# A change to a kernel

A Trainium2 kernel in raw Bass. Each change is traced through the code before it is run; then its result is given, and at the end why.

## The inputs

From the reference program:

~~~python
kernel_name = 'mk_flamingo_gated_d1_seqx_r2_3cc987'
~~~

The reference program's inputs, by name, type and shape:

~~~text
x: float32 [8, 512, 1024]
ctx_2048: float32 [8, 512, 1024]
g_xattn: float32 [1]
g_ffn: float32 [1]
L0_xattn_time_decay: float32 [1024]
L0_xattn_time_first: float32 [1024]
L0_ffn_w1: float32 [4096, 1024]
L0_ffn_b1: float32 [4096]
L0_ffn_w2: float32 [1024, 4096]
L0_ffn_b2: float32 [1024]
~~~

## The kernel

This version passes the check below. Parts that the changes do not touch are left out, as marked.

~~~python
import concourse.bass as bass
from concourse import mybir
from contextlib import ExitStack
F32 = mybir.dt.float32
BF16 = mybir.dt.bfloat16
ALU = mybir.AluOpType
ACT = mybir.ActivationFunctionType
AX = mybir.AxisListType.X
RMAX = bass.bass_isa.ReduceOp.max
class Chain:
    def __init__(self, eng, sem):
        self.eng, self.sem, self.base, self.n = eng, sem, 0, 0
    def __call__(self, ins):
        ins.then_inc(self.sem, 1)
        self.n += 1
        self.eng.wait_ge(self.sem, self.base + self.n)
    def enter(self, per_turn, turn):
        self.start = self.base + self.n
        self.base, self.n, self.per = self.start + per_turn * turn, 0, per_turn
    def leave(self, turns):
        assert self.n == self.per, (self.n, self.per)
        self.base, self.n = self.start + self.per * turns, 0
class Lagged(Chain):
    synced = 0
    def slot(self):
        if self.n - 1 > self.synced:
            self.eng.wait_ge(self.sem, self.base + self.n - 1)
        return self.n % 2
    def count(self, ins):
        ins.then_inc(self.sem, 1)
        self.n += 1
    def sync(self):
        self.eng.wait_ge(self.sem, self.base + self.n)
        self.synced = self.n
    def enter(self, per_turn, turn):
        super().enter(per_turn, turn)
        self.synced = 0
    def leave(self, turns):
        super().leave(turns)
        self.synced = 0
def ge(eng, sem, value):
    if not isinstance(value, int) or value > 0:
        eng.wait_ge(sem, value)
def flamingo_wkv_ffn(nc, x, ctx, g_xattn, g_ffn, time_decay, time_first, w1, b1, w2, b2, out):
    NB, T, D = x.shape
    I = w1.shape[0]
    P = 128
    NT = T // P
    NC = D // P
    NI = I // P
    HALF = D // 2
    CH = NC // 2
    NTB = NB
    G0 = 4
    NQ = NI // G0
    GT = 1024
    NG = NB * T // GT
    TB2 = 256
    NB2 = NB * T // TB2
    QMAX, QEPS, LNEPS = 127.0, 1e-8, 1e-5
    MAGIC = 12582912.0
    SHIFT, UCAP = 40.0, 87.0
    h_dram = nc.dram_tensor("h_spill", (NB2, P, NI, TB2), F32).ap()
    x2_dram = nc.dram_tensor("x2_spill", (NB, T, D), F32).ap()
    sw2_dram = nc.dram_tensor("sw2_row", (NC, P), F32).ap()
    def batch_view(t, b):
        return t[bass.ds(b, 1)].rearrange("o (t p) c -> p (o t) c", p=P)
    with ExitStack() as es:
        def sb(name, shape, dt):
            return es.enter_context(nc.sbuf_tensor(name, shape, dt))
        def sem(name):
            return es.enter_context(nc.semaphore(name))
        XS = NT * D
        A_W = 16384
        arena = sb("arena", [P, A_W + NB * XS], F32)
        def words(at, n):
            return arena[:, at:at + n]
        def x_at(b):
            return arena[:, bass.ds(A_W + b * XS, XS)].rearrange("p (t c) -> p t c", t=NT)
        V = [words(i * 2048, 2048).rearrange("p (t c) -> p t c", t=NT) for i in range(4)]
        EK = [words(8192 + i * 2048, 2048).rearrange("p (t c) -> p t c", t=NT) for i in range(2)]
        S_W = T + 2
        STATE = words(12288, 2 * S_W).rearrange("p (a s) -> p a s", a=2)
        ND = [words(13320 + i * 1024, 1024).rearrange("p (a s) -> p a s", a=2) for i in range(2)]
        Z = words(15368, T)
        def xqT(tb):
            return arena[:, bass.ds(tb * 2048, 2048)].bitcast(BF16).rearrange("p (c s) -> p c s", c=NC)
        HQ = [words(i * 4096, 4096).bitcast(BF16).rearrange("p (i s) -> p i s", i=NI) for i in range(2)]
        W1F0 = [words(i * D, D) for i in range(G0)]
        W1B0 = [words(8192 + i * 512, 512).bitcast(BF16) for i in range(G0)]
        X = [A_W + b * XS for b in range(NB)]
        ROWS = words(X[6] + 2048, P)
        W2T = words(X[0], 4 * XS).bitcast(BF16).rearrange("p (i h) -> p i h", i=NI)
        W1F = [words(X[4] + i * D, D) for i in range(2)]
        W1B = [words(X[4] + 2048 + i * 512, 512).bitcast(BF16) for i in range(2)]
        W1S = [words(a, 512).bitcast(BF16).rearrange("p (c i) -> p c i", c=NC)
               for a in (X[4] + 3072, X[4] + 3584, X[6], X[6] + 512)]
        W2F = words(X[5], I)
        HF = [words(X[4] + i * 2048, 2048) for i in range(4)]
        W2B = [words(X[6] + 1024 + i * 512, 512).bitcast(BF16) for i in range(2)]
        SROW = words(X[6] + 2048, D)
        BROW = words(X[6] + 3072, D)
        HST = [words(X[7] + i * GT, GT) for i in range(4)]
        X2B = [words(X[7] + i * D, D) for i in range(2)]
        T2B = [words(X[7] + (2 + i) * D, D) for i in range(2)]
        def h_ramp(tb):
            return arena[:, bass.ds(A_W - 2048 + tb * XS, 2048)].rearrange("p (i s) -> p i s", i=G0)
        w1T0 = sb("w1T0", [P, G0, NC, P], BF16)
        qb = sb("qb", [P, 2, D], BF16)
        identf = sb("identf", [P, P], F32)
        identb = sb("identb", [P, P], BF16)
        hmax = sb("hmax", [P, G0 * NTB + (NI - G0) * NG], F32)
        nm, ss, lv, rstd, rt, kb = (sb(n, [P, 2 * NT], F32) for n in
                                        ("nm", "ss", "lv", "rstd", "rt", "kb"))
        bns = sb("bns", [P, NT, 12], F32)
        bnm = sb("bnm", [P, NT, 2], F32)
        NTT = NB * NT
        nm2, ss2, mx2, rs2, tq2, qs, qo = (sb(n, [P, NTT], F32) for n in
                                           ("nm2", "ss2", "mx2", "rs2", "tq2", "qs", "qo"))
        cols = sb("cols", [P, 2 * NC + NI], F32)
        td, tf_, b1c = cols[:, 0:NC], cols[:, NC:2 * NC], cols[:, 2 * NC:2 * NC + NI]
        am1, sw1, iw1, sc1 = (sb(n, [P, 2 * G0], F32) for n in ("am1", "sw1", "iw1", "sc1"))
        am2, sw2 = (sb(n, [P, NC], F32) for n in ("am2", "sw2"))
        dec, eu, lsc, lbi = (sb(n, [P, NC], F32) for n in ("dec", "eu", "lsc", "lbi"))
        one = sb("one", [P, 24], F32)
        g2, tg = one[:, 0:2], one[:, 2:4]
        eps_c, magic_c = one[:, 4:5], one[:, 5:6]
        amr, ams, y0, y1, y2c, isx, sx = (one[:, i:i + 1] for i in range(6, 13))
        hmr, hms, sh, ish, tsh, iw2 = (one[:, i:i + 1] for i in range(13, 19))
        psum = es.enter_context(nc.psum_tensor("psum", [P, 8, 512], F32))
        def bank(k):
            return psum[:, k, :]
        def bank_t(k):
            return psum[:, k, :].bitcast(BF16).rearrange("p (c i) -> p c i", c=NC)
        SQ = psum[:, 6:8, :]
        SQ_LAST = (SQ, psum[:, 4:6, :])
        ident_f, ident_ok = sem("ident_f"), sem("ident_ok")
        const_ld, rows_zero, rows_T, w1a_ld = sem("const_ld"), sem("rows_zero"), sem("rows_T"), sem("w1a_ld")
        g_ld = sem("g_ld")
        x0_ld = [sem(f"x0_ld{t}") for t in range(NT)]
        x_ld = [sem(f"x_ld{i}") for i in range(2)]
        v_ld = [sem(f"v_ld{i}") for i in range(4)]
        tanh_ok, memset_ok, const_dve, const_ok = sem("tanh_ok"), sem("memset_ok"), sem("const_dve"), sem("const_ok")
        w1a_inv, w1a_b, w1a_t, w1_ready = sem("w1a_inv"), sem("w1a_b"), sem("w1a_t"), sem("w1_ready")
        bn_ready, x_r0, x_coef = sem("bn_ready"), sem("x_r0"), sem("x_coef")
        ek_ready, ekv_ready, ekv_dve = sem("ek_ready"), sem("ekv_ready"), sem("ekv_dve")
        bn2_ready = sem("bn2_ready")
        kv_T, scans, nd_ready, recip, y_ready, y_T, z_ready, x2_dve, x2_pool = (
            sem(n) for n in ("kv_T", "scans", "nd_ready", "recip", "y_ready", "y_T", "z_ready", "x2_dve", "x2_pool"))
        x2_sq, x2_max = sem("x2_sq"), sem("x2_max")
        x2_st, x2_st7 = sem("x2_st"), sem("x2_st7")
        v2_ready, r2_ready, am_ready, amr_ready, ylog_ready, q_coef = (
            sem(n) for n in ("v2_ready", "r2_ready", "am_ready", "amr_ready", "ylog_ready", "q_coef"))
        xn_ready, qb_ready, xq_T, xq_ready = (sem(n) for n in ("xn_ready", "qb_ready", "xq_T", "xq_ready"))
        mm1, gelu, h_max = sem("mm1"), sem("gelu"), sem("h_max")
        h_st = [sem(f"h_st{i}") for i in range(4)]
        w1_ld = [sem(f"w1_ld{i}") for i in range(2)]
        w1_inv, w1_b, w1_T = sem("w1_inv"), sem("w1_b"), sem("w1_T")
        w2_ld = sem("w2_ld")
        w2_inv, w2_b, w2_T, w2_ready = (sem(n) for n in ("w2_inv", "w2_b", "w2_T", "w2_ready"))
        sw2_st, srow_ld, brow_ld = sem("sw2_st"), sem("srow_ld"), sem("brow_ld")
        hm_ready, hmr_ready, h_coef, srow_ok, brow_ok = (
            sem(n) for n in ("hm_ready", "hmr_ready", "h_coef", "srow_ok", "brow_ok"))
        hf_ld = [sem(f"hf_ld{i}") for i in range(4)]
        hn_ready, hq_ready, mm2 = (sem(n) for n in ("hn_ready", "hq_ready", "mm2"))
        x2b_ld = [sem(f"x2b_ld{i}") for i in range(2)]
        x2b_ok, o_ready = sem("x2b_ok"), sem("o_ready")
        o_st = [sem(f"o_st{i}") for i in range(2)]
        dve_own, act_own = sem("dve_own"), sem("act_own")
        act_stat, pool_own = sem("act_stat"), sem("pool_own")
        act_steps, pool_steps, dve_steps = sem("act_steps"), sem("pool_steps"), sem("dve_steps")
        RAMP_GELU = G0 * NTB
        LAST = NB - 1
        EKV_DVE = (2, 3)
        SHARED = (1, 5, 6)
        def dve_chunks(b, c):
            return (NC - len(SHARED)) * b + c + 1 - sum(m <= c for m in SHARED)
        def pool_chunks(b, c):
            return len(SHARED) * b + sum(m <= c for m in SHARED)
        def wait_x2(eng, b, c):
            eng.wait_ge(x2_dve, dve_chunks(b, c))
            eng.wait_ge(x2_pool, pool_chunks(b, c))
        X_BN = {0: (0, 1), 1: (2,), 2: (3,)}
        X2_SUM, X2_SQUARE = {2: (0, 1), 3: (2,), 6: (3,)}, {3: 0, 4: 1, 5: 2, 6: 3}
        AHEAD = 2 * NT
        with nc.Block() as block:
            @block.sync
            def _(sp):
                def load_x(b, par):
                    sp.dma_start(x_at(b), batch_view(x, b)).then_inc(x_ld[par], 16)
                    load_v(b, par)
                def load_v(b, par):
                    for hf in range(2):
                        sp.dma_start(V[2 * par + hf], batch_view(ctx, b)[:, :, hf * HALF:(hf + 1) * HALF]
                                     ).then_inc(v_ld[2 * par + hf], 16)
                def load_x0(t):
                    sp.dma_start(x_at(0)[:, t, :], x[0, t * P:(t + 1) * P, :]).then_inc(x0_ld[t], 16)
                load_x0(0)
                for i, g in enumerate((g_xattn, g_ffn)):
                    sp.dma_start(g2[:, i:i + 1], g.rearrange("(a n) -> a n", a=1).to_broadcast([P, 1])
                                 ).then_inc(g_ld, 16)
                for t in range(1, NT):
                    load_x0(t)
                sp.wait_ge(rows_zero, 1)
                sp.dma_start(ROWS[0:NC, :], time_decay.rearrange("(c p) -> c p", p=P)).then_inc(const_ld, 16)
                sp.dma_start(ROWS[NC:2 * NC, :], time_first.rearrange("(c p) -> c p", p=P)).then_inc(const_ld, 16)
                sp.dma_start(ROWS[2 * NC:2 * NC + NI, :], b1.rearrange("(i p) -> i p", p=P)).then_inc(const_ld, 16)
                load_v(0, 0)
                load_x(1, 1)
                def store_x2(b, done):
                    wait_x2(sp, b, NC - 1)
                    sp.dma_start(batch_view(x2_dram, b), x_at(b)).then_inc(done, 16)
                def next_load(b, par):
                    sp.wait_ge(kv_T, NC * (b + 1))
                    load_x(b + 2, par)
                next_load(0, 0)
                with sp.Fori(0, 2) as it:
                    for k in range(2):
                        b = 2 * it + 1 + k
                        store_x2(b - 1, x2_st)
                        next_load(b, (1 + k) % 2)
                store_x2(4, x2_st)
                next_load(5, 1)
                store_x2(5, x2_st)
                sp.wait_ge(kv_T, NC * LAST)
                for i in range(G0):
                    sp.dma_start(W1F0[i], w1[i * P:(i + 1) * P, :]).then_inc(w1a_ld, 16)
                store_x2(6, x2_st)
                store_x2(7, x2_st7)
                def store_ramp(tb, k):
                    sp.wait_ge(gelu, G0 * (tb + 1))
                    for i in range(G0):
                        sp.dma_start(h_dram[bass.ds(2 * tb, 2), :, i, :].rearrange("t p s -> p t s"),
                                     h_ramp(tb)[:, i, :].rearrange("p (t s) -> p t s", t=2)
                                     ).then_inc(h_st[k], 16)
                for tb in range(NTB - 1):
                    store_ramp(tb, tb % 4)
                    if tb == 4:
                        for m in (4, 5):
                            sp.dma_start(W1F[m % 2], w1[m * P:(m + 1) * P, :]).then_inc(w1_ld[m % 2], 16)
                sp.wait_ge(w1_b, 1)
                sp.dma_start(W1F[0], w1[6 * P:7 * P, :]).then_inc(w1_ld[0], 16)
                sp.wait_ge(h_st[2], 2 * 16 * G0)
                sp.wait_ge(h_max, G0 * (NTB - 1))
                sp.dma_start(W2F, w2[0:P, :]).then_inc(w2_ld, 16)
                store_ramp(7, 3)
                def turn_dma(q, jj, last):
                    j = G0 * q + jj
                    if not last or jj == 0:
                        sp.wait_ge(w1_b, j - 2)
                        sp.dma_start(W1F[(jj + 3) % 2], w1[bass.ds((j + 3) * P, P), :]
                                     ).then_inc(w1_ld[(jj + 3) % 2], 16)
                    for tg in range(NG):
                        g = NG * (j - G0) + tg
                        sp.wait_ge(gelu, RAMP_GELU + g + 1)
                        sp.dma_start(h_dram[4 * tg:4 * tg + 4, :, bass.ds(j, 1), :].rearrange("t p o s -> p t (o s)"),
                                     HST[tg].rearrange("p (t s) -> p t s", t=4)).then_inc(h_st[tg], 16)
                        if tg == 2 and jj == (1 if last else 3):
                            sp.wait_ge(w2_b, 4 * q)
                            sp.dma_start(W2F, w2[bass.ds(q * P, P), :]).then_inc(w2_ld, 16)
                        if last and jj == G0 - 1 and tg == 1:
                            sp.wait_ge(w2_inv, NC)
                            sp.dma_start(sw2_dram.rearrange("c p -> p c"), sw2[:, :],
                                         allow_slow_non_contiguous=True).then_inc(sw2_st, 16)
                            for s in h_st:
                                sp.wait_ge(s, 2 * 16 * G0 + 16 * (NI - 8 - G0))
                            sp.wait_ge(w1_T, NI - G0)
                            sp.wait_ge(mm1, RAMP_GELU + NG * (NI - 2 - G0))
                            load_h_part(0, 0)
                            load_h_part(0, 1)
                        if last and jj == G0 - 1 and tg == 2:
                            sp.wait_ge(w2_b, 4 * NC)
                            load_h_part(0, 2)
                def load_h_part(B, k):
                    sp.dma_start(HF[k].rearrange("p (i s) -> p i s", i=8),
                                 h_dram[bass.ds(B, 1), :, 8 * k:8 * k + 8, :].rearrange("o p i s -> p (o i) s")
                                 ).then_inc(hf_ld[k], 16)
                with sp.Fori(1, NQ - 1) as q:
                    for jj in range(G0):
                        turn_dma(q, jj, False)
                sp.wait_ge(h_st[3], 2 * 16 * G0)
                sp.wait_ge(h_max, G0 * NTB)
                sp.dma_start(BROW, b2.rearrange("(a n) -> a n", a=1).to_broadcast([P, D])
                             ).then_inc(brow_ld, 16)
                for jj in range(G0):
                    turn_dma(NQ - 1, jj, True)
                for s in h_st:
                    sp.wait_ge(s, 2 * 16 * G0 + 16 * (NI - G0))
                load_h_part(0, 3)
                sp.wait_ge(sw2_st, 16)
                sp.dma_start(SROW, sw2_dram.rearrange("(a c) p -> a (c p)", a=1).to_broadcast([P, D])
                             ).then_inc(srow_ld, 16)
                sp.wait_ge(x2_st, 16 * 7)
                sp.wait_ge(x2_st7, 16)
                sp.wait_ge(h_max, RAMP_GELU + NG * (NI - G0))
                def load_h(B):
                    for k in range(4):
                        sp.wait_ge(hq_ready, 4 * (B - 1) + k + 1)
                        load_h_part(B, k)
                def x2_rows(t, B):
                    return t.rearrange("b s c -> (b s) c")[bass.ds(B * TB2, TB2), :]
                def load_x2(B, tt):
                    if not isinstance(B, int) or B > 0:
                        sp.wait_ge(o_st[tt], 16 * B)
                    sp.dma_start(X2B[tt], x2_rows(x2_dram, B)[tt * P:(tt + 1) * P, :]).then_inc(x2b_ld[tt], 16)
                def store_o(B, tt):
                    sp.wait_ge(o_ready, 2 * B + tt + 1)
                    sp.dma_start(x2_rows(out, B)[tt * P:(tt + 1) * P, :], X2B[tt]).then_inc(o_st[tt], 16)
                for tt in range(2):
                    load_x2(0, tt)
                load_h(1)
                with sp.Fori(1, NB2 - 1) as B:
                    load_h(B + 1)
                    for tt in range(2):
                        store_o(B - 1, tt)
                        load_x2(B, tt)
                for tt in range(2):
                    store_o(NB2 - 2, tt)
                    load_x2(NB2 - 1, tt)
                for tt in range(2):
                    store_o(NB2 - 1, tt)
                for tt in range(2):
                    sp.wait_ge(o_st[tt], 16 * NB2)
            @block.gpsimd
            def _(pool):
                nc.gpsimd.memset(ROWS, 0.0).then_inc(rows_zero, 1)
                nc.gpsimd.memset(identf[:, :], 0.0).then_inc(ident_f, 1)
                pool.wait_ge(ident_f, 1)
                nc.gpsimd.affine_select(out=identf[:, :], in_=identf[:, :], compare_op=ALU.not_equal, fill=1.0,
                                        base=0, pattern=[[-1, P]], channel_multiplier=1).then_inc(ident_f, 1)
# ... lines 331 to 333 left out
                def round_weights(dst, src, inv, done):
                    own(nc.gpsimd.tensor_scalar(src, src, inv, MAGIC, ALU.mult, ALU.add))
                    pool.sem_inc(pool_steps, 1)
                    nc.gpsimd.tensor_scalar(dst, src, 1.0, -MAGIC, ALU.mult, ALU.add).then_inc(done, 1)
                def link(ins):
                    own(ins)
                    pool.sem_inc(pool_steps, 1)
                def x_coefs(b, par):
                    c = slice(NT * par, NT * par + NT)
                    r_, v_, t_ = rstd[:, c], rt[:, c], lv[:, c]
                    pool.wait_ge(x_r0, b + 1)
                    pool.sem_inc(pool_steps, 1)
                    link(nc.gpsimd.tensor_scalar(v_, ss[:, c], 1.0 / D, LNEPS, ALU.mult, ALU.add))
                    link(nc.gpsimd.tensor_tensor(t_, r_, r_, ALU.mult))
                    link(nc.gpsimd.tensor_tensor(t_, t_, v_, ALU.mult))
                    link(nc.gpsimd.tensor_scalar(t_, t_, -0.5, 1.5, ALU.mult, ALU.add))
                    link(nc.gpsimd.tensor_tensor(r_, r_, t_, ALU.mult))
                    link(nc.gpsimd.tensor_tensor(kb[:, c], nm[:, c], r_, ALU.mult))
                    nc.gpsimd.tensor_scalar(kb[:, c], kb[:, c], 1.0, -SHIFT, ALU.mult, ALU.add).then_inc(x_coef, 1)
                POOL_LINKS = 6
                def ekv(b, gen, par, hf, tiles):
                    pool.wait_ge(v_ld[2 * par + hf], 16 * gen)
                    for t in tiles:
                        pool.wait_ge(ek_ready, NC * b + NT * hf + t + 1)
                        v = V[2 * par + hf][:, t, :]
                        nc.gpsimd.tensor_tensor(v, v, EK[hf][:, t, :], ALU.mult).then_inc(ekv_ready, 1)
                def divide(n, s):
                    pool.wait_ge(recip, n + 1)
                    nd = ND[s % 2]
                    nc.gpsimd.tensor_tensor(nd[:, 0, :], nd[:, 0, :], nd[:, 1, :], ALU.mult).then_inc(y_ready, 1)
                def residual(b, c):
                    pool.wait_ge(z_ready, pool_chunks(b, c))
                    pool.sem_inc(pool_steps, 1)
                    xs = x_at(b)[:, :, c * P:(c + 1) * P]
                    nc.gpsimd.tensor_tensor(xs, xs, Z.rearrange("p (t c) -> p t c", t=NT), ALU.add
                                            ).then_inc(x2_pool, 1)
                def batch(b, gen, gen_next, par, last):
                    for s in range(NC):
                        if s >= 2 and s - 2 in SHARED:
                            residual(b, s - 2)
                        elif s + NC - 2 in SHARED and not (isinstance(b, int) and b == 0):
                            residual(b - 1, s + NC - 2)
                        if s < 2:
# ... lines 377 to 381 left out
                        divide(NC * b + s, s)
                        if s == 3 and not last:
                            x_coefs(b + 1, 1 - par)
                        if last and s >= CH:
                            i = s - CH
                            pool.wait_ge(w1a_inv, i + 1)
                            pool.wait_ge(kv_T, NC * LAST + CH)
                            round_weights(W1B0[i], W1F0[i], iw1[:, i:i + 1], w1a_b)
                x_coefs(0, 0)
                ekv(0, 1, 0, 0, (0, 1))
                batch(0, 1, 1, 0, False)
                with pool.Fori(0, (NB - 2) // 2) as it:
                    own.enter(2 * POOL_LINKS, it)
                    batch(2 * it + 1, it + 1, it + 2, 1, False)
                    batch(2 * it + 2, it + 2, it + 2, 0, False)
                own.leave((NB - 2) // 2)
                batch(LAST, NB // 2, None, 1, True)
                for c in (NC - 2, NC - 1):
                    if c in SHARED:
                        residual(LAST, c)
                pool.wait_ge(am_ready, 1)
                nc.gpsimd.partition_all_reduce(ams, amr, P, RMAX).then_inc(amr_ready, 1)
                def round_w1(m, slot, k):
                    pool.wait_ge(w1_inv, m + 1)
                    ge(pool, w1_T, m - 1)
                    pool.sem_inc(pool_steps, 1)
                    round_weights(W1B[slot], W1F[slot], iw1[:, G0 + k:G0 + k + 1], w1_b)
                def round_w2(u, r, slot, k):
                    pool.wait_ge(w2_inv, r + 1)
                    ge(pool, w2_T, u - 1)
                    pool.sem_inc(pool_steps, 1)
                    round_weights(W2B[slot], W2F[:, k * D:(k + 1) * D], iw2, w2_b)
                pool.wait_ge(h_st[1], 2 * 16 * G0)
                pool.wait_ge(h_max, 6 * G0)
                round_w1(0, 0, 0)
                round_w1(1, 1, 1)
                def turn_pool(q, jj, last):
                    if not last or jj < 2:
                        round_w1(G0 * (q - 1) + jj + 2, jj % 2, (jj + 2) % G0)
                    if last:
                        for u in (2 * jj, 2 * jj + 1):
                            round_w2(G0 * (q - 1) + u, q - 1 + u // 4, u % 2, u % 4)
                    else:
                        round_w2(G0 * (q - 1) + jj, q - 1, jj % 2, jj)
                for jj in range(G0):
                    turn_pool(1, jj, False)
                with pool.Fori(2, NQ - 1) as q:
                    own.enter(2 * G0, q - 2)
                    for jj in range(G0):
                        turn_pool(q, jj, False)
                own.leave(NQ - 3)
                for jj in range(G0):
                    turn_pool(NQ - 1, jj, True)
                pool.wait_ge(hm_ready, 1)
                nc.gpsimd.partition_all_reduce(hms, hmr, P, RMAX).then_inc(hmr_ready, 1)
                def add_bias(B, tt):
                    pool.wait_ge(x2b_ld[tt], 16 * (B + 1))
                    nc.gpsimd.tensor_tensor(X2B[tt], X2B[tt], BROW, ALU.add).then_inc(x2b_ok, 1)
                pool.wait_ge(brow_ok, 1)
                with pool.Fori(0, NB2) as B:
                    for tt in range(2):
                        add_bias(B, tt)
            @block.scalar
            def _(act):
                own = Chain(act, act_own)
                stat = Lagged(act, act_stat)
                def apart():
                    act.sem_inc(act_steps, 1)
                def x_rsqrt(b, par):
                    c = slice(NT * par, NT * par + NT)
                    act.wait_ge(bn_ready, b + 1)
                    own(nc.scalar.activation(lv[:, c], ss[:, c], ACT.Ln, scale=1.0 / D, bias=eps_c))
                    nc.scalar.activation(rstd[:, c], lv[:, c], ACT.Exp, scale=-0.5).then_inc(x_r0, 1)
                def exp_k(b, par, hf, tiles):
                    act.wait_ge(x_coef, b + 1)
                    ge(act, kv_T, NC * (b - 1) + CH * (hf + 1))
                    apart()
                    for t in tiles:
                        c = NT * par + t
                        nc.scalar.activation(EK[hf][:, t, :], x_at(b)[:, t, hf * HALF:(hf + 1) * HALF], ACT.Exp,
                                             scale=rstd[:, c:c + 1], bias=kb[:, c:c + 1]).then_inc(ek_ready, 1)
                def x2_sums(b, tiles):
                    wait_x2(act, b, NC - 1)
                    for t in tiles:
                        k = stat.slot()
                        apart()
                        stat.count(nc.scalar.activation(qb[:, k, :], x_at(b)[:, t, :], ACT.Identity, scale=-1.0 / D,
                                                        accum_out=nm2[:, bass.ds(NT * b + t, 1)]))
                def x2_square(b, t):
                    stat.sync()
                    if t:
                        act.wait_ge(x2_max, NT * b + t)
                    apart()
                    nc.scalar.activation(SQ, x_at(b)[:, t, :].rearrange("p (a s) -> p a s", a=2), ACT.Square,
                                         bias=nm2[:, bass.ds(NT * b + t, 1)],
                                         accum_out=ss2[:, bass.ds(NT * b + t, 1)]).then_inc(x2_sq, 1)
                def scale_y(b, c):
                    act.wait_ge(y_T, NC * b + c + 1)
                    ge(act, x2_pool, pool_chunks(b, c) - 1)
                    nc.scalar.activation(Z, bank(4 + c % 2), ACT.Identity, scale=tg[:, 0:1]).then_inc(z_ready, 1)
                def reciprocal(n, s):
                    den = ND[s % 2][:, 1, :]
                    act.wait_ge(nd_ready, n + 1)
                    own(nc.scalar.activation(den, den, ACT.Ln, scale=lsc[:, s:s + 1]))
                    nc.scalar.activation(den, den, ACT.Exp, scale=-1.0, bias=lbi[:, s:s + 1]).then_inc(recip, 1)
                def batch(b, par, first, last):
                    for s in range(NC):
                        if s >= 2 and s - 2 in SHARED:
                            scale_y(b, s - 2)
                        elif s + NC - 2 in SHARED and not first:
                            scale_y(b - 1, s + NC - 2)
                        reciprocal(NC * b + s, s)
                        if s == 0:
                            exp_k(b, par, 1, (2, 3))
                        if not last:
                            if s == 3:
                                x_rsqrt(b + 1, 1 - par)
                            if s in (4, 5):
                                exp_k(b + 1, 1 - par, 0, (2 * s - 8, 2 * s - 7))
                            if s == 7:
                                exp_k(b + 1, 1 - par, 1, (0, 1))
                        if s in X2_SUM and not first:
                            x2_sums(b - 1, X2_SUM[s])
                        if s in X2_SQUARE and not first:
                            x2_square(b - 1, X2_SQUARE[s])
                act.wait_ge(g_ld, 32)
                nc.scalar.activation(tg, g2, ACT.Tanh).then_inc(tanh_ok, 1)
                nc.scalar.preload_act_table_set("natural_log_exp_and_others")
                act.wait_ge(memset_ok, 1)
                x_rsqrt(0, 0)
                act.wait_ge(const_dve, 1)
                own(nc.scalar.activation(dec[:, :], td[:, :], ACT.Exp))
                nc.scalar.activation(dec[:, :], dec[:, :], ACT.Exp, scale=-1.0).then_inc(const_ok, 1)
                nc.scalar.activation(eu[:, :], tf_[:, :], ACT.Exp).then_inc(const_ok, 1)
                own(nc.scalar.activation(lsc[:, :], lbi[:, :], ACT.Exp))
                exp_k(0, 0, 0, range(NT))
                exp_k(0, 0, 1, (0, 1))
                batch(0, 0, True, False)
                with act.Fori(0, (NB - 2) // 2) as it:
                    own.enter(2 * (NC + 1), it)
                    stat.enter(2 * NT, it)
                    batch(2 * it + 1, 1, False, False)
                    batch(2 * it + 2, 0, False, False)
                own.leave((NB - 2) // 2)
                stat.leave((NB - 2) // 2)
                batch(LAST, 1, False, True)
                for c in (NC - 2, NC - 1):
                    if c in SHARED:
                        scale_y(LAST, c)
                x2_sums(LAST, (0,))
                stat.sync()
                for t in range(NT):
                    c = NT * LAST + t
                    if t == 1:
                        act.wait_ge(bn2_ready, 1)
                    if t >= 2:
                        act.wait_ge(x2_max, c - 1)
                    nc.scalar.activation(SQ_LAST[t % 2], x_at(LAST)[:, t, :].rearrange("p (a s) -> p a s", a=2),
                                         ACT.Square, bias=nm2[:, c:c + 1], accum_out=ss2[:, c:c + 1]
                                         ).then_inc(x2_sq, 1)
                act.wait_ge(v2_ready, 1)
                own(nc.scalar.activation(rs2[:, :], tq2[:, :], ACT.Ln))
                nc.scalar.activation(rs2[:, :], rs2[:, :], ACT.Exp, scale=-0.5).then_inc(r2_ready, 1)
                act.wait_ge(amr_ready, 2)
                own(nc.scalar.activation(y0, ams, ACT.Ln))
                nc.scalar.activation(y0, y0, ACT.Exp, scale=-0.5).then_inc(ylog_ready, 1)
                def normalise(k):
                    xt = arena[:, bass.ds(A_W + k * D, D)]
                    nc.scalar.activation(xt, xt, ACT.Identity, scale=qs[:, bass.ds(k, 1)], bias=qo[:, bass.ds(k, 1)]
                                         ).then_inc(xn_ready, 1)
                def ramp_gelu(tb, i):
                    act.wait_ge(mm1, G0 * tb + i + 1)
                    apart()
                    nc.scalar.activation(h_ramp(tb)[:, i, :], bank(i), ACT.Gelu, scale=sc1[:, i:i + 1],
                                         bias=b1c[:, i:i + 1]).then_inc(gelu, 1)
                act.wait_ge(x2_st, 16 * 7)
                act.wait_ge(x2_st7, 16)
                act.wait_ge(q_coef, 1)
                for k in range(AHEAD):
                    normalise(k)
                act.wait_ge(q_coef, 2)
                with act.Fori(0, NTB - 2) as tb:
                    for i in range(G0):
                        ramp_gelu(tb, i)
                        normalise(NT * tb + i + AHEAD)
                for tb in (NTB - 2, NTB - 1):
                    for i in range(G0):
                        ramp_gelu(tb, i)
                        if NT * tb + i + AHEAD < NTT:
                            normalise(NT * tb + i + AHEAD)
                def group_gelu(q, jj, tg):
                    j = G0 * q + jj
                    g = NG * (j - G0) + tg
                    act.wait_ge(mm1, RAMP_GELU + g + 1)
                    act.wait_ge(h_st[tg], 2 * 16 * G0 + 16 * (j - G0))
                    act.wait_ge(h_max, RAMP_GELU + g - 3)
                    apart()
                    nc.scalar.activation(HST[tg].rearrange("p (a s) -> p a s", a=2),
                                         psum[:, 2 * (tg % 2):2 * (tg % 2) + 2, :], ACT.Gelu,
                                         scale=sc1[:, G0 + jj:G0 + jj + 1], bias=b1c[:, bass.ds(j, 1)]).then_inc(gelu, 1)
                with act.Fori(1, NQ) as q:
                    for jj in range(G0):
                        for g in range(NG):
                            group_gelu(q, jj, g)
                def scale_h(B, quarters):
                    for k in quarters:
                        act.wait_ge(hf_ld[k], 16 * (B + 1))
                        nc.scalar.activation(HF[k], HF[k], ACT.Identity, scale=ish, bias=magic_c).then_inc(hn_ready, 1)
                act.wait_ge(h_coef, 1)
                scale_h(0, range(1, 4))
                with act.Fori(1, NB2) as B:
                    scale_h(B, range(4))
            @block.vector
            def _(dve):
                own = Chain(dve, dve_own)
                def scan(n, s):
                    kv = psum[:, 2 * (s % 2):2 * (s % 2) + 2, :]
                    dve.wait_ge(kv_T, n + 1)
                    ge(dve, nd_ready, n)
                    nc.vector.tensor_copy(STATE[:, :, 0:1], kv[:, :, 0:1]).then_inc(scans, 1)
                    for a in range(2):
                        nc.vector.tensor_tensor_scan(out=STATE[:, a, 1:T + 1], data0=dec[:, s:s + 1].to_broadcast([P, T]),
                                                     data1=kv[:, a, :], initial=0.0, op0=ALU.mult, op1=ALU.add
                                                     ).then_inc(scans, 1)
                    dve.wait_ge(scans, 3 * n + 3)
                    ge(dve, y_T, n - 1)
                    nc.vector.scalar_tensor_tensor(out=ND[s % 2], in0=kv, scalar=eu[:, s:s + 1],
                                                   in1=STATE[:, :, 0:T], op0=ALU.mult, op1=ALU.add
                                                   ).then_inc(nd_ready, 1)
                def residual(b, n, s):
                    dve.wait_ge(y_T, n + 1)
                    xs = x_at(b)[:, :, s * P:(s + 1) * P]
                    nc.vector.scalar_tensor_tensor(out=xs, in0=bank(4 + s % 2).rearrange("p (t c) -> p t c", t=NT),
                                                   scalar=tg[:, 0:1], in1=xs, op0=ALU.mult, op1=ALU.add
                                                   ).then_inc(x2_dve, 1)
                def newton(r, v, t):
                    own(nc.vector.tensor_tensor(t, r, r, ALU.mult))
                    own(nc.vector.tensor_tensor(t, t, v, ALU.mult))
                    own(nc.vector.tensor_scalar(t, t, -0.5, 1.5, ALU.mult, ALU.add))
                    own(nc.vector.tensor_tensor(r, r, t, ALU.mult))
                def bn_half(b, t, a):
                    return nc.vector.bn_stats(bns[:, t, 6 * a:6 * a + 6], x_at(b)[:, t, a * HALF:(a + 1) * HALF])
                def bn_join(tiles):
                    dve.sem_inc(dve_steps, 1)
                    for t in tiles:
                        last_bn = nc.vector.bn_aggr(bnm[:, t, :], bns[:, t, :])
                    own(last_bn)
                def x_bn(b, gen, par, t):
                    if gen is None:
                        dve.wait_ge(x0_ld[t], 16)
                    else:
                        dve.wait_ge(x_ld[par], 16 * gen)
                    bn_half(b, t, 0)
                    return bn_half(b, t, 1)
                def x_moments(last_bn, par):
                    own(last_bn)
                    bn_join(range(NT))
                    c = slice(NT * par, NT * par + NT)
                    own(nc.vector.tensor_scalar(nm[:, c], bnm[:, :, 0], -1.0, None, ALU.mult))
                    nc.vector.tensor_scalar(ss[:, c], bnm[:, :, 1], float(D), None, ALU.mult
                                            ).then_inc(bn_ready, 1)
                X_LINKS = 3
                X2_BN = range(1, NT)
                def x2_bn(a):
                    wait_x2(dve, LAST, CH * (a + 1) - 1)
                    for t in X2_BN:
                        last_bn = bn_half(LAST, t, a)
                    if a:
                        own(last_bn)
                        bn_join(X2_BN)
                        nc.vector.tensor_scalar(nm2[:, NT * LAST + 1:NTT], bnm[:, 1:NT, 0], -1.0, None, ALU.mult
                                                ).then_inc(bn2_ready, 1)
                def w_scales(am, sw, inv):
                    own(nc.vector.tensor_scalar(sw, am, 1.0 / QMAX, QEPS, ALU.mult, ALU.max))
                    dve.sem_inc(dve_steps, 1)
                    return nc.vector.reciprocal(inv, sw)
                def prep_w1a(i):
                    dve.wait_ge(w1a_ld, 16 * G0)
                    own(nc.vector.tensor_reduce(am1[:, i:i + 1], W1F0[i], axis=AX, op=ALU.max,
                                                apply_absolute_value=True))
                    w_scales(am1[:, i:i + 1], sw1[:, i:i + 1], iw1[:, i:i + 1]).then_inc(w1a_inv, 1)
                def evict_w1a(i):
                    dve.wait_ge(w1a_t, i + 1)
                    nc.vector.tensor_copy(w1T0[:, i], bank_t(i)).then_inc(w1_ready, 1)
                def x2_largest(b, t):
                    dve.wait_ge(x2_sq, NT * b + t + 1)
                    nc.vector.tensor_reduce(mx2[:, bass.ds(NT * b + t, 1)], SQ, axis=mybir.AxisListType.XY, op=ALU.max
                                            ).then_inc(x2_max, 1)
                def batch(b, gen_next, par, first, last):
                    for s in range(NC):
                        n = NC * b + s
                        scan(n, s)
                        if s >= 2 and s - 2 not in SHARED:
                            residual(b, n - 2, s - 2)
                        elif s < 2 and s + NC - 2 not in SHARED and not first:
                            residual(b - 1, n - 2, s + NC - 2)
                        if s in X_BN and not last:
                            for t in X_BN[s]:
                                last_bn = x_bn(b + 1, gen_next, 1 - par, t)
                            if t == NT - 1:
                                x_moments(last_bn, 1 - par)
                        if last and 1 <= s <= G0:
                            prep_w1a(s - 1)
                        if s >= 4 and not first:
                            x2_largest(b - 1, s - 4)
                        if last and s == CH + 2:
                            x2_bn(0)
                own(nc.vector.memset(eps_c, LNEPS))
                own(nc.vector.memset(STATE[:, :, :], 0.0))
                nc.vector.memset(magic_c, MAGIC).then_inc(memset_ok, 1)
                for t in range(NT):
                    last_bn = x_bn(0, None, 0, t)
# ... lines 694 to 713 left out
                N = NC * NB
                for c in (NC - 2, NC - 1):
                    if c not in SHARED:
                        residual(LAST, N - NC + c, c)
                x2_bn(1)
                for t in range(NT):
                    dve.wait_ge(x2_sq, NT * LAST + t + 1)
                    nc.vector.tensor_reduce(mx2[:, NT * LAST + t:NT * LAST + t + 1], SQ_LAST[t % 2],
                                            axis=mybir.AxisListType.XY, op=ALU.max).then_inc(x2_max, 1)
                nc.vector.tensor_scalar(tq2[:, :], ss2[:, :], 1.0 / D, LNEPS, ALU.mult, ALU.add).then_inc(v2_ready, 1)
                dve.wait_ge(v2_ready, 1)
                dve.wait_ge(x2_max, NTT)
                own(nc.vector.reciprocal(qo[:, :], tq2[:, :]))
                own(nc.vector.tensor_tensor(qo[:, :], qo[:, :], mx2[:, :], ALU.mult))
# ... lines 728 to 742 left out
                def round_x(k, t):
                    dve.wait_ge(xn_ready, k + 1)
                    ge(dve, xq_T, k - 1)
                    tb_x = arena[:, bass.ds(A_W + k * D, D)]
                    nc.vector.tensor_scalar(qb[:, t % 2, :], tb_x, MAGIC, -MAGIC, ALU.add, ALU.add).then_inc(qb_ready, 1)
                def evict_x(tb, t):
                    dve.wait_ge(xq_T, NT * tb + t + 1)
                    nc.vector.tensor_copy(xqT(tb)[:, :, t * P:(t + 1) * P], bank_t(4 + t)).then_inc(xq_ready, 1)
                def ramp_max(tb, i):
                    c = G0 * tb + i
                    dve.wait_ge(gelu, c + 1)
                    nc.vector.tensor_reduce(hmax[:, bass.ds(c, 1)], h_ramp(tb)[:, i, :], axis=AX, op=ALU.max,
                                            apply_absolute_value=True).then_inc(h_max, 1)
                def prep_w1(m, slot, k, gen):
                    col = G0 + k
                    dve.wait_ge(w1_ld[slot], 16 * gen)
                    own(nc.vector.tensor_reduce(am1[:, col:col + 1], W1F[slot], axis=AX, op=ALU.max,
                                                apply_absolute_value=True))
                    own(w_scales(am1[:, col:col + 1], sw1[:, col:col + 1], iw1[:, col:col + 1]))
                    nc.vector.tensor_scalar(sc1[:, col:col + 1], sw1[:, col:col + 1], sx, None, ALU.mult).then_inc(w1_inv, 1)
# ... lines 763 to 798 left out
                def evict_w1(m, slot):
                    dve.wait_ge(w1_T, m + 1)
                    nc.vector.tensor_copy(W1S[slot], bank_t(6 + slot % 2)).then_inc(w1_ready, 1)
                def prep_w2(r):
                    dve.wait_ge(w2_ld, 16 * (r + 1))
                    c = bass.ds(r, 1)
                    own(nc.vector.tensor_reduce(am2[:, c], W2F, axis=AX, op=ALU.max, apply_absolute_value=True))
                    w_scales_last = w_scales(am2[:, c], sw2[:, c], iw2)
                    w_scales_last.then_inc(w2_inv, 1)
                W2_LINKS = 2
                def evict_w2(u, r, k):
                    dve.wait_ge(w2_T, u + 1)
                    nc.vector.tensor_copy(W2T[:, 8 * k:8 * k + 8, bass.ds(r * P, P)], bank_t(4 + k % 2)).then_inc(w2_ready, 1)
# ... lines 812 to 817 left out
                def group_max(q, jj, tg_):
                    g = NG * (G0 * (q - 1) + jj) + tg_
                    dve.wait_ge(gelu, RAMP_GELU + g + 1)
                    nc.vector.tensor_reduce(hmax[:, bass.ds(RAMP_GELU + g, 1)], HST[tg_], axis=AX, op=ALU.max,
                                            apply_absolute_value=True).then_inc(h_max, 1)
# ... lines 823 to 858 left out
                def round_h(B, k, par):
                    dve.wait_ge(hn_ready, 4 * B + k)
                    if not isinstance(B, int) or B >= 2:
                        dve.wait_ge(mm2, 2 * (B - 1))
                    nc.vector.tensor_scalar(HQ[par][:, 8 * k:8 * k + 8, :],
                                            HF[k].rearrange("p (i s) -> p i s", i=8), -MAGIC, None, ALU.add
                                            ).then_inc(hq_ready, 1)
                def finish(B, tt):
                    dve.wait_ge(mm2, 2 * B + tt + 1)
                    own(nc.vector.tensor_tensor(T2B[tt].rearrange("p (a s) -> p a s", a=2),
                                                psum[:, 2 * tt:2 * tt + 2, :],
                                                SROW.rearrange("p (a s) -> p a s", a=2), ALU.mult))
                    dve.wait_ge(x2b_ok, 2 * B + tt + 1)
                    nc.vector.tensor_tensor(X2B[tt], X2B[tt], T2B[tt], ALU.add).then_inc(o_ready, 1)
# ... lines 873 to 885 left out
                with dve.Fori(0, (NB2 - 2) // 2) as it:
                    own.enter(4, it)
                    for par in range(2):
                        B = 2 * it + 2 + par
# ... lines 890 to 897 left out
            def _(pe):
                def transposes(dst, src, n, ident):
                    for i in range(n):
                        last = nc.tensor.transpose(dst(i), src(i), ident)
                    return last
# ... lines 903 to 905 left out
                def kv_transpose(b, par, c):
                    n, hf, cc = NC * b + c, c // CH, c % CH
                    if cc == 0:
                        pe.wait_ge(ekv_ready, NC * b + NT * (hf + 1) - len(EKV_DVE))
                    ge(pe, nd_ready, n - 1)
                    for a, src in enumerate((V[2 * par + hf], EK[hf])):
                        last = transposes(lambda t: bank(2 * (c % 2) + a)[:, t * P:(t + 1) * P],
                                          lambda t: src[:, t, cc * P:(cc + 1) * P], NT, identf[:, :])
                    last.then_inc(kv_T, 1)
                def y_transpose(b, s):
                    pe.wait_ge(y_ready, NC * b + s + 1)
                    bb, c = (b, s - 2) if s >= 2 else (b - 1, s + NC - 2)
                    if not isinstance(bb, int) or bb >= 0:
                        if c in SHARED:
                            pe.wait_ge(z_ready, pool_chunks(bb, c))
                        else:
                            pe.wait_ge(x2_dve, dve_chunks(bb, c))
                    transposes(lambda t: bank(4 + s % 2)[:, t * P:(t + 1) * P],
                               lambda t: ND[s % 2][:, 0, t * P:(t + 1) * P], NT, identf[:, :]).then_inc(y_T, 1)
                def batch(b, par, first, last):
                    for s in range(NC):
                        if s < NC - 1:
                            kv_transpose(b, par, s + 1)
                        elif not last:
                            kv_transpose(b + 1, 1 - par, 0)
                        if s:
                            y_transpose(b, s - 1)
                        elif not first:
                            y_transpose(b - 1, NC - 1)
# ... lines 935 to 947 left out
                def xq_transpose(k, t):
                    pe.wait_ge(qb_ready, k + 1)
                    ge(pe, xq_ready, k - 3)
                    transposes(lambda c: bank_t(4 + t)[:, c, :], lambda c: qb[:, t % 2, c * P:(c + 1) * P], NC,
                               identb[:, :]).then_inc(xq_T, 1)
                def w1_transpose(m, slot):
                    pe.wait_ge(w1_b, m + 1)
                    pe.wait_ge(w1_ready, G0 + m - 1)
                    transposes(lambda c: bank_t(6 + slot)[:, c, :], lambda c: W1B[slot][:, c * P:(c + 1) * P], NC,
                               identb[:, :]).then_inc(w1_T, 1)
                def ramp_product(tb, i):
                    ge(pe, gelu, G0 * (tb - 1) + i + 1)
                    for c in range(NC):
                        last = nc.tensor.matmul(bank(i), w1T0[:, i, c, :], xqT(tb)[:, c, :],
                                                start=(c == 0), stop=(c == NC - 1))
                    last.then_inc(mm1, 1)
                def ramp(tb, more):
                    pe.wait_ge(xq_ready, NT * (tb + 1))
                    for i in range(G0):
                        ramp_product(tb, i)
                        if more:
                            for t in ((0, 1), (2,), (3,), ())[i]:
                                xq_transpose(NT * (tb + 1) + t, t)
                        elif i in (1, 2):
                            w1_transpose(i - 1, i - 1)
                pe.wait_ge(x2_max, NTT)
                for t in range(NT):
                    xq_transpose(t, t)
# ... lines 976 to 980 left out
                def w2_transpose(u, slot):
                    pe.wait_ge(w2_b, u + 1)
                    ge(pe, w2_ready, u - 1)
                    transposes(lambda c: bank_t(4 + slot)[:, c, :], lambda c: W2B[slot][:, c * P:(c + 1) * P], NC,
                               identb[:, :]).then_inc(w2_T, 1)
                def group_product(q, jj, tg_):
                    j = G0 * q + jj
                    g = NG * (j - G0) + tg_
                    if tg_ == 0:
                        pe.wait_ge(w1_ready, j + 1)
                    pe.wait_ge(gelu, RAMP_GELU + g - 1)
                    for c in range(NC):
                        for h in range(2):
                            last = nc.tensor.matmul(bank(2 * (tg_ % 2) + h), W1S[jj][:, c, :],
                                                    xqT(2 * tg_ + h)[:, c, :], start=(c == 0), stop=(c == NC - 1))
                    last.then_inc(mm1, 1)
                def turn_pe(q, jj, last):
                    for k in range(NG):
                        group_product(q, jj, k)
                    if not last or jj < 2:
                        w1_transpose(G0 * (q - 1) + jj + 2, jj % 2)
                    if last:
                        for u in (2 * jj, 2 * jj + 1):
                            w2_transpose(G0 * (q - 1) + u, u % 2)
                    else:
                        w2_transpose(G0 * (q - 1) + jj, jj % 2)
# ... lines 1007 to 1013 left out
                def block_product(B, par):
                    for tt in range(2):
                        ge(pe, o_ready, 2 * (B - 1) + tt + 1)
                        for i in range(NI):
                            if tt == 0 and i % 8 == 0:
                                pe.wait_ge(hq_ready, 4 * B + i // 8 + 1)
                            for h in range(2):
                                last = nc.tensor.matmul(bank(2 * tt + h), HQ[par][:, i, tt * P:(tt + 1) * P],
                                                        W2T[:, i, h * 512:(h + 1) * 512],
                                                        start=(i == 0), stop=(i == NI - 1))
                        last.then_inc(mm2, 1)
# ... lines 1025 to 1030 left out
_INS = ['x', 'ctx_2048', 'g_xattn', 'g_ffn', 'L0_xattn_time_decay', 'L0_xattn_time_first',
        'L0_ffn_w1', 'L0_ffn_b1', 'L0_ffn_w2', 'L0_ffn_b2']
def kernel(**inputs):
# ... lines 1034 to 1039 left out
    for name in _INS:
        a = _np.ascontiguousarray(inputs[name])
        arrays[f"in_{name}_dram"] = a
        args.append(nc.dram_tensor(f"in_{name}_dram", a.shape, _mybir.dt.from_np(a.dtype), kind="ExternalInput").ap())
    shape = inputs['x'].shape
    args.append(nc.dram_tensor("out_0_dram", shape, _mybir.dt.float32, kind="ExternalOutput").ap())
# ... lines 1046 to 1049 left out
~~~

## The check

Each version is built for the chip and then run in the instruction-level simulator with its race detector on. The run must end, and the outputs must be finite and agree with the reference within bounds. A version can fail by a data race, a semaphore race, a deadlock, NaN or inf, wrong values, a read of memory that it has not written, or a refusal by the build. The simulator fills memory that was never written with NaN and refuses most reads of bytes that still belong to an earlier tile. The race detector takes semaphore waits and drains, with what follows from them, as order. Queue order serves between TensorE's matmuls and transposes, except in the row-tile case below; on another engine it does not order a compute instruction's write after an earlier compute instruction's read, whatever the distance. It also counts as data races, when nothing orders them, two engines on one PSUM bank and 32-partition quadrant, reads included; two matmuls from different row tiles of one tiling mode into one bank and quadrant; and two Pool instructions in which different Q7 cores both read or both write the same 16 partitions, the cores being counted from each operand's start partition. A wait on an engine's compute instruction covers its earlier compute instructions. Most reads of SBUF or PSUM bytes last written under another tensor's name are refused, padding included.

## Change 1, to the kernel above

~~~diff
--- before.py
+++ after.py
@@ -172,7 +172,7 @@
         RAMP_GELU = G0 * NTB
         LAST = NB - 1
         EKV_DVE = (2, 3)
-        SHARED = (1, 5, 6)
+        SHARED = (0, 1, 5, 6, 7)
         def dve_chunks(b, c):
             return (NC - len(SHARED)) * b + c + 1 - sum(m <= c for m in SHARED)
         def pool_chunks(b, c):
~~~

### Trace

1. The diff has one hunk: `SHARED` goes from (1, 5, 6) to (0, 1, 5, 6, 7). Chunks 0 and 7 of each batch move from the DVE `residual` to ACT `scale_y` plus the Pool `residual`. Touched are PSUM banks 4 (chunk 0) and 5 (chunk 7), buffer `Z`, the chunk columns of `x_at(b)`, and semaphores `z_ready`, `x2_pool`, `x2_dve`. The counting functions change with it. No name or shape is added.

2. Do the totals agree with NC = 8? `dve_chunks(b, c)` is 3b + c + 1 - (shared members up to c). It gives 3b+1, 3b+2, 3b+3 for c = 2, 3, 4, and 3b+3 for c = 7. `pool_chunks` gives 5b+1, 5b+2, 5b+3, 5b+4, 5b+5 for c = 0, 1, 5, 6, 7. DVE issues residuals at s = 4, 5, 6 only, and its branch for s < 2 never fires. Pool issues 0, 1, 5 at s = 2, 3, 7, then 6, 7 at s = 0, 1 of the next batch. After batch 7 the counts are 24 and 40, as `wait_x2` asks.

3. Is anything dropped or doubled at the ends? In batch 0, `first` on ACT and `isinstance(b, int) and b == 0` on Pool skip chunks 6 and 7 of batch -1. After LAST, ACT and Pool loop over (6, 7), both now shared, and the DVE tail does neither. No chunk is lost or done twice.

4. Can `Z`, a single buffer, be overwritten early? `scale_y` has `ge(act, x2_pool, pool_chunks(b, c) - 1)`. At (0, 0) that is 0 and skipped, with no earlier reader. At (1, 0) it is 5, so Pool's chunk 7 of batch 0 has read `Z`. At (7, 7) it is 39. Pool waits `z_ready` at exactly `pool_chunks(b, c)`. Each counter has one incrementing engine, so no different increment can meet a wait.

5. Is PSUM still guarded? `y_transpose(b, 2)` rewrites bank 4 and waits `z_ready` 5b+1, ACT's read of chunk 0. `y_transpose(b, 1)` rewrites bank 5 and waits `z_ready` for (b-1, 7), 5b. `y_transpose(b, 4)` waits `x2_dve` 3b+1, the DVE read of chunk 2. At any time the other engine holds the other bank. Pool never touches PSUM, since it reads `Z`.

6. Does a cycle appear from the longer shared run 5, 6, 7, 0, 1? ACT turn s = 2 of batch b waits `y_T` 8b+1 and `x2_pool` 5b. The latter comes from Pool turn s = 1, whose `z_ready` 5b comes from ACT turn s = 1. That one waits `y_T` 8b, from PE turn 0, which needs `divide(b-1, 7)` and `z_ready` of chunk 5, ACT turn 7 of the previous batch. Every edge goes to an earlier turn or an earlier place. `x2_sums(b-1)` at ACT s = 2 needs `x2_dve` 3b, issued in batch b-1, and `x2_pool` 5b. At ACT s = 4, `x2_square` waits DVE turn 4, whose scan needs `y_T` for chunk 2; that needs ACT's chunk 0 at turn 2. Pool's s < 2 lines are left out in `batch`; the `exp_k` tiles are issued on ACT by s = 0, so the printed lines show no cycle.

7. Can Pool write columns of chunk 0 while ACT or DVE still reads them? ACT's `exp_k` for half 0 precedes `scale_y(b, 0)`, and the wait on `z_ready` covers those earlier reads. DVE's statistics reads reach Pool through `bn_ready`, `x_r0`. Chunk 7 belongs to half 1, whose `exp_k` ended at s = 0. Pool and DVE columns are disjoint.

8. The tail: ACT's square for t = 1 writes `SQ_LAST[1]`, banks 4 and 5. ACT is now the last reader of bank 5, and queue order does not cover a write after a read there. `x2_sums(LAST, (0,))` first runs `wait_x2`, with `x2_pool` 40, which follows `z_ready` 40, which follows the read. The DVE reads are covered by `x2_dve` 24.

9. Other consumers: `x2_bn(0)` at DVE s = 6 of LAST waits 23 and 37. DVE did chunks 2, 3 at s = 4, 5, and Pool does chunks 0, 1 at its s = 2, 3. `store_x2` uses `wait_x2`. `h_ramp(0)` lies over `Z`, but ACT has already waited for `x2_pool` 40.

10. Are per-turn chain counts disturbed? Neither residual nor `scale_y` uses `own` or `stat`, so 12 Pool links and 18 ACT links per turn stand. `tg` is now first used by ACT at s = 2; `own` waits after the tanh cover it. The values are the same sum.

11. PE lines 935 to 947 and DVE lines 694 to 713 are left out, so a hard-coded count there cannot be excluded. The riskiest new access is the reuse of bank 5 and `Z` across the batch boundary, closed by the `z_ready` wait in `y_transpose` and the `x2_pool` wait in `scale_y`. The forecast is a pass.

Verdict before the run: it passes the check (chance of passing: 88 in 100).

### Result

The version failed with a data race.

~~~text
PsumBankConflict: PSUM bank conflict (core 0): Activation WRITE(psum) and the earlier DVE READ(psum) both use PSUM bank 6, partitions 0-31, and nothing orders them: the earlier instruction is DVE instruction #444 and engine Activation is only synchronized with DVE instructions through #443.
Prior Instruction I-3305 : DVE TensorReduce wait:S[x2_sq]>=28 out=[dt.float32@mx2_set+27:[[32, 128], [1, 1]]] in=[dt.float32@psum_set+3072:[[4096, 128], [512, 2], [1, 512]]] op=AluOpType.max axis=AxisListType.XY  update:S[x2_max]++1
Current Instruction I-2128 : ACT Activation wait:S[act_stat]>=29 out=[dt.float32@psum_set+3072:[[4096, 128], [1, 1024]], dt.float32@ss2_set+28:[[32, 128], [1, 1]]] in=[dt.float32@arena_set+45056:[[49152, 128], [1, 1024]], dt.float32@nm2_set+28:[[32, 128], [1, 1]], 1, 0] func=ActivationFunctionType.Square  update:S[x2_sq]++1
~~~

## Trying a fix

ACT's first tail `Square` (column 28, t = 0) writes `SQ`, banks 6 and 7, while DVE's `x2_largest(LAST - 1, 3)`, which waits `x2_sq` 28 and raises `x2_max` to 28, may still read them. ACT's own wait there is `act_stat` 29. That reduce sits at DVE turn s = 7 of LAST, after the scan. Before the change, `wait_x2` in `x2_sums(LAST, (0,))` covered it through the DVE residual of chunk 7 in the tail. With 7 in `SHARED`, DVE's last residual is chunk 4 at s = 6, so `x2_dve` 24 comes too early. The loop needs a wait for `x2_max` `NT * LAST`, 28. In `x2_square` with t = 0 the next batch's `nd_ready` wait in `reciprocal` still covers the reduce, so only the tail needs mending.

~~~diff
--- before.py
+++ after.py
@@ -531,4 +531,5 @@
                 x2_sums(LAST, (0,))
                 stat.sync()
+                act.wait_ge(x2_max, NT * LAST)
                 for t in range(NT):
                     c = NT * LAST + t
~~~

The count 28 is reached exactly by the DVE reduce named in the message, so the write to banks 6 and 7 follows that read. The reduce needs only `x2_sq` 28, raised at ACT turn 6, so no cycle arises. Increment 29 follows the new `Square` and hence the wait. Later tail squares keep their waits. What remains is a second lost order in the left-out lines; a pass is likely. Chance of passing: 88 in 100.

The patched version passed the check.

The run confirms that the one added wait closes the reported race and that no other fault shows; the patched version was not run on a chip. It cures the fault and keeps all five shared chunks. The two were ordered before the change as well, so the wait takes back only the overlap that was the fault. "needs only `x2_sq` 28" is false: DVE's turn-7 `scan` precedes it. ACT's turn-7 `reciprocal` has already waited for that scan's `nd_ready`, so there is still no cycle. A t = 0 branch in the loop would serve too.

## Why change 1 failed

Two engines on one bank and quadrant need an order, reads included: the check states it, and so does the Trainium skill's PSUM page. The old order was incidental: a wait on an engine's compute instruction covers its earlier compute instructions, whatever they read. That page says the chip does not arbitrate and colliding reads return wrong data. The order is missing there too; whether the two accesses would meet depends on timing, and no run on a chip is shown.

The trace in hindsight. Step 8 went wrong. It examined "ACT's square for t = 1 writes `SQ_LAST[1]`, banks 4 and 5" and closed with "The DVE reads are covered by `x2_dve` 24". That holds for the DVE's residual reads of banks 4 and 5 (chunks 2 and 4 in bank 4, chunk 3 in bank 5), but the t = 0 write was never visited.

The step took the `x2_dve` wait as a fence without asking which DVE instruction now gives its last increment. The printed DVE `batch` could have answered: `if s >= 4 and not first:` still issues reads of `SQ` after the last residual, at s = 6 and s = 7.

Step 2 had already found "DVE issues residuals at s = 4, 5, 6 only", which was the fact needed. The counts 24 and 40, the chunk formulas, the waits 23 and 37 and the link counts recount correctly. The forecast in step 11 rested on bank 5 and `Z`, which were indeed guarded.

To carry over. When work moves off an engine, find the last increment that each wait on that engine's counter now reaches, and list the reads and writes issued after it that the old last increment used to cover, other buffers and banks included. Each one that conflicts with an access behind the wait needs an order of its own, unless another wait still gives it.
